# A change to a kernel

A Trainium2 kernel in raw Bass. Each change is traced through the code before it is run; then its result is given, and at the end why.

## The inputs

The reference program's inputs, by name, type and shape:

~~~text
x: float32 [32, 56, 256]
ctx_2048: float32 [32, 1500, 256]
g_xattn: float32 [1]
g_ffn: float32 [1]
L0_xattn_Wq: float32 [256, 256]
L0_xattn_Wk: float32 [256, 256]
L0_xattn_Wv: float32 [256, 256]
L0_ffn_W_gate: float32 [16, 256]
L0_ffn_W_qkv: float32 [768, 256]
~~~

## The kernel

This version passes the check below. Parts that the changes do not touch are left out, as marked.

~~~python
from contextlib import ExitStack
import concourse.bass as bass
from concourse import mybir
F32 = mybir.dt.float32
F32R = mybir.dt.float32r
F16 = mybir.dt.float16
BF16 = mybir.dt.bfloat16
ALU = mybir.AluOpType
ACT = mybir.ActivationFunctionType
AX = mybir.AxisListType
P = 128
B, N, D = 32, 56, 256
M = 1500
H, DH = 32, 8
FH, FD = 16, 16
TILES = 12
MT = M // TILES
PAIRS = B // 2
HALF = 64
IC = D // P
G = 8
HQ = H // 4
SLOTS = ((0, 3), (3, 3), (6, 2))
VW = DH + 1
PAIR_TILES = 2 * TILES
AHEAD_P, AHEAD_T = 3, 5
SEL_W = 4 * VW
SEL_XC = (HQ - 1) * SEL_W
VB = 6
LN_EPS, RMS_EPS = 1e-5, 1e-6
MASKED = -3.0e38
def gated_attention_kernel(nc, x, ctx_in, g_xattn, g_ffn, wq, wk, wv, w_gate, w_qkv, out):
    with ExitStack() as stack:
        def sb(name, shape, dt=F32):
            return stack.enter_context(nc.sbuf_tensor(name, shape, dt))
        def psum(name, shape):
            return stack.enter_context(nc.psum_tensor(name, shape, F32))
        def sem(name):
            return stack.enter_context(nc.semaphore(name))
        S = psum("S", [P, 4, 512])
        PV = psum("PV", [P, 512])
        Y = psum("Y", [P, 512])
        XC = psum("XC", [P, 512])
        XK = psum("XK", [P, 512])
        x_ctx = XC[:, 0:256].rearrange("p (c m) -> p c m", c=IC)
        x_key = XK[:, 0:256].bitcast(F16).rearrange("p (c m) -> p c m", c=4)
        ident = sb("ident", [P, P])
        ident16 = sb("ident16", [P, P], F16)
# ... lines 49 to 53 left out
        gates = sb("gates", [P, 2])
        tg = sb("tg", [P, 2])
        wn_kv = sb("wn_kv", [P, 2, 2, D])
        wn_q = sb("wn_q", [P, 2, D])
        wn_qkv = sb("wn_qkv", [P, 6, D])
        wn_g = sb("wn_g", [FH, D])
        w_hi = sb("w_hi", [P, IC, 2, H, DH], F32R)
        w_lo = sb("w_lo", [P, IC, 2, H, DH], F32R)
        wq_t = sb("wq_t", [P, IC, D])
        wqkv_t = sb("wqkv_t", [P, IC, 3 * D])
        wg_t = sb("wg_t", [P, IC, FH])
        xs = sb("xs", [P, PAIRS + 1, D])
        q_t = sb("q_t", [P, G, PAIRS + 1, P], F16)
        CH = 4
        stats = sb("stats", [P, 2, PAIRS + 1, 6])
        mv = sb("mv", [P, 2, PAIRS, 2])
        ve = sb("ve", [P, 2, PAIRS])
        vln = sb("vln", [P, 2, PAIRS])
        rst = sb("rst", [P, 2, PAIRS])
        nt = sb("nt", [P, CH * H])
        xn = sb("xn", [P, CH, D])
        xn_t = sb("xn_t", [P, CH, IC, P])
        q_sb = sb("q_sb", [P, 2, CH * H, DH])
        q_ms = sb("q_ms", [P, CH * H])
        q_ln = sb("q_ln", [P, CH * H])
        q_r = sb("q_r", [P, CH * H])
        q4 = sb("q4", [P, CH * G, 4, 32], F16)
        cx = sb("cx", [P, 2, TILES, D])
        cth = sb("cth", [P, 2, IC, P], F32R)
        ctl = sb("ctl", [P, 2, IC, P], F32R)
# ... lines 84 to 100 left out
        kt = sb("kt", [P, G, P], F16)
        q_bd = sb("q_bd", [P, 2, G, 4, N], F16)
        prob = sb("prob", [P, 2, H * N])
        q_sq = prob[:, 0, 0:CH * H * DH].rearrange("p (h d) -> p h d", d=DH)
        pvs = sb("pvs", [P, HQ * N])
        got = sb("got", [P, H * VW])
        rden = sb("rden", [P, H])
# ... lines 108 to 130 left out
        pt = sb("pt", [P, 8, P])
        ry = sb("ry", [P, FH])
        yo = sb("yo", [P, FH, FD])
        ld_kv, ld_w, ld_gates, ld_x, ld_pad = map(sem, ("ld_kv", "ld_w", "ld_gates", "ld_x", "ld_pad"))
        s_fill, s_id, s_const, s_wkv, s_wt, s_wc, s_tanh = map(sem, (
            "s_fill", "s_id", "s_const", "s_wkv", "s_wt", "s_wc", "s_tanh"))
        s_dc = sem("s_dc")
        ln_stat, ln_agg, ln_ve, ln_ln, ln_r0, ln_x = map(sem, (
            "ln_stat", "ln_agg", "ln_ve", "ln_ln", "ln_r0", "ln_x"))
        nw = sem("nw")
        q_tr, q_te, q_mm, q_cp, q_sqd, q_msd, q_lnd, q_r0, q_red, q_hat, q_hi, q_lo1, q_lo, q_t4, q_done = map(sem, (
            "q_tr", "q_te", "q_mm", "q_cp", "q_sqd", "q_msd", "q_lnd", "q_r0", "q_red", "q_hat", "q_hi", "q_lo1", "q_lo",
            "q_t4", "q_done"))
# ... lines 144 to 158 left out
            "f_gdif", "f_gexp", "f_kv", "f_rep", "f_t2", "f_kst", "f_ksb", "f_vsb", "f_att", "f_smax", "f_sdif",
            "f_exp"))
        f_t3, f_pt, f_y, f_ry, f_out, f_stored = map(sem, ("f_t3", "f_pt", "f_y", "f_ry", "f_out", "f_stored"))
        def ffn_steps(eng, step):
            for u in range(-4, 2):
                step(u, u)
            with eng.Fori(0, (PAIRS - 6) // 2) as i:
                U = eng.snap(i * 2)
                for u in (2, 3):
                    step(u, U + u)
            for u in range(PAIRS - 4, PAIRS):
                step(u, u)
        def is_tile(t):
            return 0 <= t < PAIRS
        def ffn_store(sp):
            with sp.Fori(0, PAIRS) as t:
                sp.wait_ge(f_out, t + 1)
                for j in range(2):
                    sp.dma_start(out[bass.ds(t * 2 + j, 1)].rearrange("o n d -> (o n) d"),
                                 xs[HALF * j:HALF * j + N, bass.ds(t + 1, 1)].rearrange("p o d -> p (o d)")
                                 ).then_inc(f_stored, 16)
            sp.wait_ge(f_stored, 16 * B)
        def ffn_gpsimd(pool):
            def build_k(T):
                pool.wait_ge(f_kst, T + 1)
# ... lines 184 to 190 left out
        def norm_estimate(act, which):
            act.wait_ge(ln_ve, which + 1)
            nc.scalar.activation(vln[:, which], ve[:, which], ACT.Ln).then_inc(ln_ln, 1)
            act.wait_ge(ln_ln, which + 1)
            nc.scalar.activation(rst[:, which], vln[:, which], ACT.Exp, scale=-0.5).then_inc(ln_r0, 1)
        def newton_step(dve, y, arg, tmp, base):
            nc.vector.tensor_tensor(tmp, y, y, ALU.mult).then_inc(nw, 1)
            dve.wait_ge(nw, base + 1)
            nc.vector.scalar_tensor_tensor(tmp, tmp, -0.5, arg, ALU.mult, ALU.mult).then_inc(nw, 1)
            dve.wait_ge(nw, base + 2)
            nc.vector.scalar_tensor_tensor(y, tmp, 1.5, y, ALU.add, ALU.mult).then_inc(nw, 1)
            dve.wait_ge(nw, base + 3)
        def layer_norm(dve, which, nw_base):
            for t in range(PAIRS):
                dve.wait_ge(ln_stat, which * (PAIRS + 1) + t + 1)
                nc.vector.bn_aggr(mv[:, which, t], stats[:, which, t + 1]).then_inc(ln_agg, 1)
            dve.wait_ge(ln_agg, (which + 1) * PAIRS)
            nc.vector.tensor_scalar(ve[:, which], mv[:, which, :, 1], LN_EPS, None, ALU.add).then_inc(ln_ve, 1)
            dve.wait_ge(ln_r0, which + 1)
            newton_step(dve, rst[:, which], ve[:, which], nt[:, 0:PAIRS], nw_base)
        def normed(dst, which, t):
            tile = bass.ds(t, 1)
            return nc.vector.tensor_scalar(
                dst, xs[:, bass.ds(t + 1, 1)].rearrange("p o d -> p (o d)"), mv[:, which, tile, 0], rst[:, which, tile],
                ALU.subtract, ALU.mult)
        def ffn_scalar(act):
            norm_estimate(act, 1)
            def gate_exp(T):
                act.wait_ge(f_gdif, T + 1)
                nc.scalar.activation(gexp[:], gdif[:], ACT.Exp, accum_out=gsum[:]).then_inc(f_gexp, 1)
# ... lines 221 to 238 left out
            def score_exp(T):
                act.wait_ge(f_sdif, T + 1)
                nc.scalar.activation(pr[:, :, 0:N], sdif[:], ACT.Exp, scale=FD ** -0.5).then_inc(f_exp, 1)
            def q_out(t, T):
                act.wait_ge(f_q, T + 1)
                nc.scalar.copy(qt2[:, t % 2], XK[:, 0:256].rearrange("p (c m) -> p c m", c=2)).then_inc(f_qt, 1)
            def step(u, U):
                if is_tile(u + 3):
                    x_out(U + 3)
                if is_tile(u):
                    probs_out(U)
                if is_tile(u + 2):
                    k_out(u + 2, U + 2)
                if is_tile(u + 1):
                    values(u + 1, U + 1)
                    score_exp(U + 1)
                if is_tile(u + 3):
                    q_out(u + 3, U + 3)
                    gate_exp(U + 3)
            ffn_steps(act, step)
        def ffn_vector(dve):
            layer_norm(dve, 1, 3 + 3 * CH)
            def row(T):
                return xs[:, bass.ds(T + 1, 1)].rearrange("p o d -> p (o d)")
            def gate(t, T):
                logits = XK[:, 256:256 + FH]
                dve.wait_ge(f_q, T + 1)
                dve.wait_ge(f_qt, T + 1)
                nc.vector.tensor_reduce(gmax[:], logits, AX.X, ALU.max).then_inc(f_gate, 1)
                dve.wait_ge(f_gate, T * 6 + 1)
                nc.vector.tensor_scalar(gdif[:], logits, gmax[:], None, ALU.subtract).then_inc(f_gdif, 1)
                nc.vector.scalar_tensor_tensor(gkey[:], logits, gmax[:], first[:], ALU.is_equal, ALU.mult
                                               ).then_inc(f_gate, 1)
                dve.wait_ge(f_gate, T * 6 + 2)
                nc.vector.tensor_reduce(gkmax[:], gkey[:], AX.X, ALU.max).then_inc(f_gate, 1)
                dve.wait_ge(f_gate, T * 6 + 3)
                nc.vector.tensor_scalar(pick[:], gkey[:], gkmax[:], None, ALU.is_equal).then_inc(f_gate, 1)
                dve.wait_ge(f_gate, T * 6 + 4)
                dve.wait_ge(f_proj, T + 1)
                nc.vector.tensor_tensor(kvm[:], Y[:].rearrange("p (e h d) -> p e h d", e=2, h=FH),
                                        pick[:].rearrange("p (e h o) -> p e h o", e=1, o=1)
                                        .broadcast_to((P, 2, FH, FD)), ALU.mult).then_inc(f_gate, 1)
                dve.wait_ge(f_gate, T * 6 + 5)
                nc.vector.tensor_reduce(kvs[:], kvm[:].rearrange("p e h d -> p e d h"), AX.X, ALU.add
# ... lines 283 to 313 left out
            def step(u, U):
                if is_tile(u + 1):
                    centre(u + 1, U + 1)
                if is_tile(u + 4):
                    if u + 4 > 0:
                        dve.wait_ge(f_t1, U + 4)
                    normed(xn2[:], 1, U + 4).then_inc(f_xn, 1)
                if is_tile(u + 3):
                    gate(u + 3, U + 3)
                if is_tile(u):
                    finish(U)
            ffn_steps(dve, step)
        def ffn_tensor(pe):
# ... lines 327 to 377 left out
            def weigh2(t, T):
                pe.wait_ge(f_pt, T + 1)
                pe.wait_ge(f_vsb, T + 1)
                if t > 0:
                    pe.wait_ge(f_out, T)
                for h in range(8):
                    for j in range(2):
                        tail = nc.tensor.matmul(
                            PV[HALF * j:HALF * j + HALF, h * 2 * (FD + 1):(h + 1) * 2 * (FD + 1)],
                            pt[:, h, HALF * j:HALF * j + HALF], vs_bd[:, t % 2, j].rearrange("p h d -> p (h d)"),
                            start=True, stop=True)
                tail.then_inc(f_y, 1)
            def step(u, U):
                if is_tile(u + 1):
                    score2(u + 1, U + 1)
                if is_tile(u + 3):
                    x_transpose(U + 3)
                if is_tile(u):
                    prob_transpose(u, U)
                if is_tile(u + 2):
                    k_transpose(u + 2, U + 2)
                if is_tile(u + 3):
                    project2(u + 3, U + 3)
                if is_tile(u):
                    weigh2(u, U)
            ffn_steps(pe, step)
        def batch_rows(par):
            return slice(HALF * par, HALF * par + N)
        block = stack.enter_context(nc.Block())
        @block.sync
        def _(sp):
            sp.dma_start(wn_kv[:, 0], wk.rearrange("(r p) i -> p r i", p=P)).then_inc(ld_kv, 16)
            sp.dma_start(wn_kv[:, 1], wv.rearrange("(r p) i -> p r i", p=P)).then_inc(ld_kv, 16)
            sp.dma_start(wn_q[:], wq.rearrange("(r p) i -> p r i", p=P)).then_inc(ld_w, 16)
            sp.dma_start(gates[:, 0:1], g_xattn.rearrange("(o a) -> o a", o=1).broadcast_to((P, 1))
                         ).then_inc(ld_gates, 16)
            sp.dma_start(gates[:, 1:2], g_ffn.rearrange("(o a) -> o a", o=1).broadcast_to((P, 1))
                         ).then_inc(ld_gates, 16)
            for j in range(2):
                batch = x.rearrange("(p j) n d -> j n p d", j=2)[j]
                sp.dma_start(xs[HALF * j:HALF * j + N, 1:PAIRS + 1], batch).then_inc(ld_x, 16)
                sp.dma_start(xs[HALF * j + N:HALF * j + HALF, 1:PAIRS + 1], batch[0:HALF - N]).then_inc(ld_x, 16)
            sp.dma_start(wn_qkv[:], w_qkv.rearrange("(r p) i -> p r i", p=P)).then_inc(ld_w, 16)
            sp.dma_start(wn_g[:], w_gate).then_inc(ld_w, 16)
            rows = ctx_in.rearrange("b (p t) d -> b p t d", t=TILES)
            for b in range(2):
                sp.dma_start(cx[MT:P, b], rows[b, 0:P - MT]).then_inc(ld_pad, 16)
                sp.dma_start(cx[0:MT, b], rows[b]).then_inc(ctx_loaded[b], 16)
            with sp.Fori(0, PAIRS - 1) as pair:
                for b in range(2):
                    sp.wait_ge(t1_done, pair * PAIR_TILES + TILES * (b + 1))
                    sp.dma_start(cx[0:MT, b], rows[bass.ds(pair * 2 + (2 + b), 1)].rearrange("o p t d -> (o p) t d")
                                 ).then_inc(ctx_loaded[b], 16)
            sp.wait_ge(t1_done, B * TILES - TILES)
            sp.dma_start(cx[0:MT, 0], rows[0]).then_inc(ctx_loaded[0], 16)
            ffn_store(sp)
        @block.gpsimd
        def _(pool):
            nc.gpsimd.memset(c_eps[:], RMS_EPS)
            nc.gpsimd.memset(c_half[:], -0.5)
            nc.gpsimd.memset(c_three[:], 1.5)
            nc.gpsimd.memset(ident[:], 0.0).then_inc(s_id, 1)
            pool.wait_ge(s_id, 1)
            nc.gpsimd.affine_select(out=ident[:], in_=ident[:], compare_op=ALU.not_equal, fill=1.0, base=0,
                                    pattern=[[-1, P]], channel_multiplier=1).then_inc(s_id, 1)
            nc.gpsimd.memset(causal[:], 0.0).then_inc(s_id, 1)
            pool.wait_ge(s_id, 3)
            nc.gpsimd.affine_select(out=causal[:], in_=causal[:], compare_op=ALU.is_ge, fill=MASKED, base=0,
                                    pattern=[[1, HALF]], channel_multiplier=-1).then_inc(s_id, 1)
            nc.gpsimd.memset(v9[:], 1.0)
            nc.gpsimd.memset(xs[:, 0], 0.0)
            nc.gpsimd.memset(q_t[:, :, PAIRS], 0.0)
            nc.gpsimd.memset(pr[:], 0.0)
            nc.gpsimd.memset(vs_bd[:], 0.0).then_inc(s_fill, 1)
            pool.wait_ge(s_fill, 1)
            for h in range(2):
                tail = nc.gpsimd.memset(vs_bd[HALF * h:HALF * h + HALF, :, :, h, FD], 1.0)
            tail.then_inc(s_fill, 1)
            def build_q(par, pair, g):
                src = q_t[:, g, bass.ds(pair, 1), HALF * par:HALF * par + N]
                nc.gpsimd.tensor_tensor(q_bd[:, par, g], src.broadcast_to((P, 4, N)), mask_q[:], ALU.mult
                                        ).then_inc(qbd_ready, 1)
            def keys_rsqrt(T, k):
                pool.wait_ge(ms_done, T + 1)
                nc.gpsimd.tensor_tensor(kme[:, k % 2], kms[:, k % 2], c_eps[:], ALU.add).then_inc(me_done, 1)
                pool.wait_ge(me_done, T + 1)
                pool.wait_ge(r0_done, T + 1)
                nc.gpsimd.tensor_tensor(kmh[:], kme[:, k % 2], c_half[:], ALU.mult)
                nc.gpsimd.tensor_tensor(kn1[:], kr0[:, k % 2], kr0[:, k % 2], ALU.mult).then_inc(newton, 1)
                pool.wait_ge(newton, T * 4 + 1)
                nc.gpsimd.tensor_tensor(kn2[:], kn1[:], kmh[:], ALU.mult).then_inc(newton, 1)
                pool.wait_ge(newton, T * 4 + 2)
                nc.gpsimd.tensor_tensor(kn3[:], kn2[:], c_three[:], ALU.add).then_inc(newton, 1)
                pool.wait_ge(newton, T * 4 + 3)
                nc.gpsimd.tensor_tensor(kr[:, k % 2], kn3[:], kr0[:, k % 2], ALU.mult).then_inc(newton, 1)
            pool.wait_ge(s_fill, 2)
            pool.wait_ge(s_const, 1)
            pool.wait_ge(q_done, CH)
            for g in range(G):
                build_q(0, 0, g)
            for k in range(AHEAD_P + 1):
                keys_rsqrt(k, k)
            with pool.Fori(0, PAIRS) as pair:
                T0 = pool.snap(pair * PAIR_TILES)
                for k in range(1, PAIR_TILES + 1):
                    keys_rsqrt(T0 + (k + AHEAD_P), k + AHEAD_P)
                    if 2 <= k % TILES < 2 + G:
                        par = k // TILES
                        build_q(1 - par, pair + par, k % TILES - 2)
            ffn_gpsimd(pool)
        @block.scalar
        def _(act):
            act.wait_ge(ld_gates, 32)
            nc.scalar.activation(tg[:], gates[:], ACT.Tanh).then_inc(s_tanh, 1)
            nc.scalar.preload_act_table_set("natural_log_exp_and_others")
            act.wait_ge(s_wt, 1)
            nc.scalar.copy(wq_t[:].rearrange("p c (r o) -> p c r o", r=2),
                           S[:, 2].rearrange("p (c r o) -> p c r o", c=IC, r=2)).then_inc(s_wc, 1)
            for n, bank in enumerate((S[:, 3], Y, XK)):
                nc.scalar.copy(wqkv_t[:, :, n * 256:n * 256 + 256].rearrange("p c (r o) -> p c r o", r=2),
                               bank[:].rearrange("p (c r o) -> p c r o", c=IC, r=2)).then_inc(s_wc, 1)
            nc.scalar.copy(wg_t[:], XC[:, 0:IC * FH].rearrange("p (c o) -> p c o", c=IC)).then_inc(s_wc, 1)
            norm_estimate(act, 0)
            for c in range(CH + 2):
                if 1 <= c <= CH:
                    act.wait_ge(q_msd, c)
                    nc.scalar.activation(q_ln[:], q_ms[:], ACT.Ln).then_inc(q_lnd, 1)
                    act.wait_ge(q_lnd, c)
                    nc.scalar.activation(q_r[:], q_ln[:], ACT.Exp, scale=-0.5).then_inc(q_r0, 1)
                if c < CH:
                    act.wait_ge(q_tr, c + 1)
                    nc.scalar.copy(xn_t[:].rearrange("p (a u) c m -> p a (u c m)", a=2), S[:, 0:2]).then_inc(q_te, 1)
                if c >= 2:
                    act.wait_ge(q_t4, c - 1)
                    for u, bank in enumerate((XC, Y, XK, PV)):
                        tail = nc.scalar.copy(q_t[:, :, (c - 2) * CH + u],
                                              bank[:].bitcast(F16).rearrange("p (g m) -> p g m", g=G))
                    tail.then_inc(q_done, 1)
                if c < CH:
                    act.wait_ge(q_mm, c + 1)
                    if c > 0:
                        act.wait_ge(q_red, c)
                    nc.scalar.activation(q_sq.rearrange("p (a h) d -> p a (h d)", a=2), S[:, 2:4], ACT.Square,
                                         scale=DH ** -0.5).then_inc(q_sqd, 1)
                    nc.scalar.copy(q_sb[:, c % 2].rearrange("p (a h) d -> p a (h d)", a=2), S[:, 2:4]
                                   ).then_inc(q_cp, 1)
            def drain_projection(T, k):
                act.wait_ge(proj_done, T + 1)
                nc.scalar.copy(v9[:, k % VB, 0:H * VW].rearrange("p (h c) -> p h c", c=VW)[:, :, 0:DH],
                               Y[:, 256:512].rearrange("p (h d) -> p h d", d=DH))
                y_keys = Y[:, 0:256].rearrange("p (h d) -> p h d", d=DH)
                nc.scalar.activation(ksq[:, k % 2], y_keys, ACT.Square, scale=DH ** -0.5).then_inc(sq_done, 1)
                if k >= 2:
                    act.wait_ge(khat_done, T - 1)
                nc.scalar.copy(kc[:, k % 2], y_keys).then_inc(y_free, 1)
            def context_hi(T, k):
                act.wait_ge(t1_done, T + 1)
                nc.scalar.copy(cth[:, k % 2], x_ctx).then_inc(cth_ready, 1)
            def keys_estimate(T, k):
                act.wait_ge(me_done, T + 1)
                nc.scalar.activation(kln[:, k % 2], kme[:, k % 2], ACT.Ln).then_inc(kln_done, 1)
                act.wait_ge(kln_done, T + 1)
                nc.scalar.activation(kr0[:, k % 2], kln[:, k % 2], ACT.Exp, scale=-0.5).then_inc(r0_done, 1)
            def exps(T, k, half, scores, done):
                act.wait_ge(scores, T + 1)
# ... lines 543 to 577 left out
        def _(dve):
            for h in range(FH):
                nc.vector.memset(first[:, h:h + 1], float(FH - h))
            dve.wait_ge(s_id, 4)
            nc.vector.tensor_copy(ident16[:], ident[:])
            nc.vector.tensor_reduce(mask4[:], ident[:].rearrange("p (q h d) -> p h q d", q=4, h=4), AX.XY,
                                    ALU.add).then_inc(s_dc, 1)
            nc.vector.tensor_reduce(mask8[:], ident[:].rearrange("p (h d) -> p h d", h=8), AX.X, ALU.add)
            nc.vector.tensor_copy(spread[:], ident[0:HALF, 0:N].rearrange("p (o k) -> p o k", o=1)
                                  .broadcast_to((HALF, 8, N)))
            dve.wait_ge(s_dc, 1)
            nc.vector.tensor_copy(mask_q[:], mask4[:].rearrange("p (h o) -> p h o", o=1).broadcast_to((P, 4, N))
                                  ).then_inc(s_const, 1)
            dve.wait_ge(s_wkv, 1)
            for w in range(2):
                for c in range(IC):
                    for r in range(2):
                        src = S[:, w].rearrange("p (c r h d e) -> p c r e h d", c=IC, r=2, h=8, d=DH)[:, c, r]
                        at = w * 16 + r * 8
                        nc.vector.tensor_copy(w_hi[:, c, :, at:at + 8], src).then_inc(s_dc, 1)
            dve.wait_ge(s_dc, 9)
            for w in range(2):
                for c in range(IC):
                    for r in range(2):
                        src = S[:, w].rearrange("p (c r h d e) -> p c r e h d", c=IC, r=2, h=8, d=DH)[:, c, r]
                        at = w * 16 + r * 8
                        nc.vector.tensor_tensor(w_lo[:, c, :, at:at + 8], src,
                                                w_hi[:, c, :, at:at + 8].bitcast(F32), ALU.subtract
                                                ).then_inc(s_wc, 1)
            dve.wait_ge(ld_x, 64)
            for t in range(PAIRS):
                nc.vector.bn_stats(stats[:, 0, t + 1], xs[:, t + 1]).then_inc(ln_stat, 1)
            layer_norm(dve, 0, 0)
            def rows_normed(c):
                if c > 0:
                    dve.wait_ge(q_tr, c)
                for u in range(CH):
                    tail = normed(xn[:, u], 0, c * CH + u)
                tail.then_inc(ln_x, 1)
            rows_normed(0)
            for c in range(CH + 1):
                if c > 0:
                    dve.wait_ge(q_sqd, c)
                    nc.vector.tensor_reduce(q_ms[:], q_sq, AX.X, ALU.add).then_inc(q_red, 1)
                    dve.wait_ge(q_red, c)
                    nc.vector.tensor_scalar(q_ms[:], q_ms[:], RMS_EPS, None, ALU.add).then_inc(q_msd, 1)
                if c + 1 < CH:
                    rows_normed(c + 1)
                if c > 0:
                    dve.wait_ge(q_r0, c)
                    newton_step(dve, q_r[:], q_ms[:], nt[:], c * 3)
                    dve.wait_ge(q_cp, c)
                    q = q_sb[:, (c - 1) % 2]
                    nc.vector.tensor_tensor(q, q, q_r[:].rearrange("p (h o) -> p h o", o=1)
                                            .broadcast_to((P, CH * H, DH)), ALU.mult).then_inc(q_hat, 1)
                    dve.wait_ge(q_hat, c)
                    if c > 1:
                        dve.wait_ge(q_t4, c - 1)
                    hat = q.rearrange("p (g o h) d -> p g o (h d)", o=1, h=4)
                    nc.vector.tensor_copy(q4[:, :, 0:2], hat.broadcast_to((P, CH * G, 2, 32))).then_inc(q_hi, 1)
                    dve.wait_ge(q_hi, c)
                    nc.vector.tensor_tensor(q4[:, :, 2:3], hat, q4[:, :, 0:1], ALU.subtract).then_inc(q_lo1, 1)
                    dve.wait_ge(q_lo1, c)
                    nc.vector.tensor_copy(q4[:, :, 3], q4[:, :, 2]).then_inc(q_lo, 1)
            def context_lo(T, k):
                dve.wait_ge(cth_ready, T + 1)
                nc.vector.tensor_tensor(ctl[:, k % 2], x_ctx, cth[:, k % 2].bitcast(F32), ALU.subtract
                                        ).then_inc(ctl_ready, 1)
            def keys_ms(T, k):
                dve.wait_ge(sq_done, T + 1)
                nc.vector.tensor_reduce(kms[:, k % 2], ksq[:, k % 2], AX.X, ALU.add).then_inc(ms_done, 1)
            def keys_norm(T, k):
                dve.wait_ge(newton, T * 4 + 4)
                nc.vector.tensor_tensor(khat[:], kc[:, k % 2],
                                        kr[:, k % 2].rearrange("p (h o) -> p h o", o=1).broadcast_to((P, H, DH)),
                                        ALU.mult).then_inc(khat_done, 1)
            hat = khat[:].rearrange("p (g h) d -> p g (h d)", h=4)
            def keys_hi(T, k):
                dve.wait_ge(khat_done, T + 1)
                nc.vector.tensor_copy(kp[:, k % 2, :, 0], hat).then_inc(hi_done, 1)
            def keys_lo(T, k):
                dve.wait_ge(hi_done, T + 1)
# ... lines 660 to 684 left out
            def end_add(par, tile, done):
                rows = batch_rows(par)
                dve.wait_ge(att_done, done)
                row = xs[rows, bass.ds(tile, 1)].rearrange("p o (i l d) -> p (o l) i d", i=4, l=HQ)
                nc.vector.tensor_tensor(row, row, att[rows].rearrange("p (l i) d -> p l i d", i=4), ALU.add
                                        ).then_inc(x1_done, 1)
            def end_stats(tile, done):
                dve.wait_ge(x1_done, done)
                nc.vector.bn_stats(stats[:, 1, bass.ds(tile, 1)].rearrange("p o s -> p (o s)"),
                                   xs[:, bass.ds(tile, 1)].rearrange("p o d -> p (o d)")).then_inc(ln_stat, 1)
# ... lines 695 to 710 left out
                    end_add(par, tile, done)
                if late == 5 and par:
                    end_stats(tile, done)
            dve.wait_ge(q_done, CH)
            nc.vector.memset(PV[:], 1.0).then_inc(pv_done, 1)
            dve.wait_ge(s_tanh, 1)
            context_lo(0, 0)
            context_lo(1, 1)
# ... lines 719 to 739 left out
        @block.tensor
        def _(pe):
            pe.wait_ge(s_id, 4)
            pe.wait_ge(ld_kv, 32)
            for w in range(2):
                for c in range(IC):
                    for r in range(2):
                        tail = nc.tensor.transpose(S[:, w, (c * 2 + r) * P:(c * 2 + r + 1) * P],
                                                   wn_kv[:, w, r, c * P:c * P + P], ident[:])
            tail.then_inc(s_wkv, 1)
            pe.wait_ge(ld_w, 48)
            for c in range(IC):
                for r in range(2):
                    nc.tensor.transpose(S[:, 2, (c * 2 + r) * P:(c * 2 + r + 1) * P], wn_q[:, r, c * P:c * P + P],
                                        ident[:])
            for n, bank in enumerate((S[:, 3], Y, XK)):
                for c in range(IC):
                    for r in range(2):
                        nc.tensor.transpose(bank[:, (c * 2 + r) * P:(c * 2 + r + 1) * P],
                                            wn_qkv[:, 2 * n + r, c * P:c * P + P], ident[:])
            for c in range(IC):
                tail = nc.tensor.transpose(XC[:, c * FH:c * FH + FH], wn_g[:, c * P:c * P + P], ident[0:FH, 0:FH])
            tail.then_inc(s_wt, 1)
            pe.wait_ge(s_wc, 13)
            for c in range(CH + 1):
                if c < CH:
                    pe.wait_ge(ln_x, c + 1)
                    for u in range(CH):
                        for k in range(IC):
                            tail = nc.tensor.transpose(
                                S[:, u // 2, ((u % 2) * IC + k) * P:((u % 2) * IC + k + 1) * P],
                                xn[:, u, k * P:k * P + P], ident[:])
                    tail.then_inc(q_tr, 1)
                    pe.wait_ge(q_te, c + 1)
                    if c > 0:
                        pe.wait_ge(q_cp, c)
                    for u in range(CH):
                        for k in range(IC):
                            tail = nc.tensor.matmul(S[:, 2 + u // 2, (u % 2) * D:(u % 2) * D + D], xn_t[:, u, k],
                                                    wq_t[:, k], start=(k == 0), stop=(k == IC - 1))
                    tail.then_inc(q_mm, 1)
                if c > 0:
                    pe.wait_ge(q_lo, c)
                    if c > 1:
                        pe.wait_ge(q_done, c - 1)
                    for u, bank in enumerate((XC, Y, XK, PV)):
                        for g in range(G):
                            tail = nc.tensor.transpose(bank[:].bitcast(F16)[:, g * P:g * P + P],
                                                       q4[:, u * G + g].rearrange("p a r -> p (a r)"), ident16[:])
                    tail.then_inc(q_t4, 1)
            pe.wait_ge(q_done, CH)
            def context_transpose(T, k):
                tile = k % TILES
                for c in range(IC):
                    tail = nc.tensor.transpose(x_ctx[:, c], cx[:, (k // TILES) % 2, tile, c * P:c * P + P], ident[:])
                tail.then_inc(t1_done, 1)
# ... lines 796 to 880 left out
_INS = ["x", "ctx_2048", "g_xattn", "g_ffn", "L0_xattn_Wq", "L0_xattn_Wk", "L0_xattn_Wv", "L0_ffn_W_gate",
        "L0_ffn_W_qkv"]
def kernel(**inputs):
# ... lines 884 to 889 left out
    for name in _INS:
        a = _np.ascontiguousarray(inputs[name])
        arrays[f"in_{name}_dram"] = a
        args.append(nc.dram_tensor(f"in_{name}_dram", a.shape, _mybir.dt.from_np(a.dtype), kind="ExternalInput").ap())
    args.append(nc.dram_tensor("out_0_dram", (B, N, D), _mybir.dt.float32, kind="ExternalOutput").ap())
# ... lines 895 to 898 left out
~~~

## The check

Each version is built for the chip and then run in the instruction-level simulator with its race detector on. The run must end, and the outputs must be finite and agree with the reference within bounds. A version can fail by a data race, a semaphore race, a deadlock, NaN or inf, wrong values, a read of memory that it has not written, or a refusal by the build. The simulator fills memory that was never written with NaN and refuses most reads of bytes that still belong to an earlier tile.

## Change 1, to the kernel above

~~~diff
--- before.py
+++ after.py
@@ -23,6 +23,8 @@
 SLOTS = ((0, 3), (3, 3), (6, 2))
 VW = DH + 1
 PAIR_TILES = 2 * TILES
+CT = 2
+CHUNKS = PAIRS // CT
 AHEAD_P, AHEAD_T = 3, 5
 SEL_W = 4 * VW
 SEL_XC = (HQ - 1) * SEL_W
@@ -64,20 +66,19 @@
         wg_t = sb("wg_t", [P, IC, FH])
         xs = sb("xs", [P, PAIRS + 1, D])
         q_t = sb("q_t", [P, G, PAIRS + 1, P], F16)
-        CH = 4
         stats = sb("stats", [P, 2, PAIRS + 1, 6])
         mv = sb("mv", [P, 2, PAIRS, 2])
         ve = sb("ve", [P, 2, PAIRS])
         vln = sb("vln", [P, 2, PAIRS])
         rst = sb("rst", [P, 2, PAIRS])
-        nt = sb("nt", [P, CH * H])
-        xn = sb("xn", [P, CH, D])
-        xn_t = sb("xn_t", [P, CH, IC, P])
-        q_sb = sb("q_sb", [P, 2, CH * H, DH])
-        q_ms = sb("q_ms", [P, CH * H])
-        q_ln = sb("q_ln", [P, CH * H])
-        q_r = sb("q_r", [P, CH * H])
-        q4 = sb("q4", [P, CH * G, 4, 32], F16)
+        nt = sb("nt", [P, CT * H])
+        xn = sb("xn", [P, 2, CT, D])
+        xn_t = sb("xn_t", [P, 2, CT, IC, P])
+        q_sb = sb("q_sb", [P, 2, CT * H, DH])
+        q_ms = sb("q_ms", [P, CT * H])
+        q_ln = sb("q_ln", [P, CT * H])
+        q_r = sb("q_r", [P, CT * H])
+        q4 = sb("q4", [P, 2, CT * G, 4, 32], F16)
         cx = sb("cx", [P, 2, TILES, D])
         cth = sb("cth", [P, 2, IC, P], F32R)
         ctl = sb("ctl", [P, 2, IC, P], F32R)
@@ -101,7 +102,7 @@
         kt = sb("kt", [P, G, P], F16)
         q_bd = sb("q_bd", [P, 2, G, 4, N], F16)
         prob = sb("prob", [P, 2, H * N])
-        q_sq = prob[:, 0, 0:CH * H * DH].rearrange("p (h d) -> p h d", d=DH)
+        q_sq = prob[:, 0, 0:2 * CT * H * DH].rearrange("p (b h d) -> p b h d", b=2, d=DH)
         pvs = sb("pvs", [P, HQ * N])
         got = sb("got", [P, H * VW])
         rden = sb("rden", [P, H])
@@ -131,9 +132,11 @@
         pt = sb("pt", [P, 8, P])
         ry = sb("ry", [P, FH])
         yo = sb("yo", [P, FH, FD])
-        ld_kv, ld_w, ld_gates, ld_x, ld_pad = map(sem, ("ld_kv", "ld_w", "ld_gates", "ld_x", "ld_pad"))
-        s_fill, s_id, s_const, s_wkv, s_wt, s_wc, s_tanh = map(sem, (
-            "s_fill", "s_id", "s_const", "s_wkv", "s_wt", "s_wc", "s_tanh"))
+        ld_q, ld_kv, ld_qkv, ld_gates, ld_pad = map(sem, (
+            "ld_q", "ld_kv", "ld_qkv", "ld_gates", "ld_pad"))
+        ld_x = [sem("ld_x0"), sem("ld_x1")]
+        wt_q, wt_kv, wt_qkv, wc_act, wc_kv = map(sem, ("wt_q", "wt_kv", "wt_qkv", "wc_act", "wc_kv"))
+        s_fill, s_id, s_const, s_tanh = map(sem, ("s_fill", "s_id", "s_const", "s_tanh"))
         s_dc = sem("s_dc")
         ln_stat, ln_agg, ln_ve, ln_ln, ln_r0, ln_x = map(sem, (
             "ln_stat", "ln_agg", "ln_ve", "ln_ln", "ln_r0", "ln_x"))
@@ -159,6 +162,17 @@
             "f_gdif", "f_gexp", "f_kv", "f_rep", "f_t2", "f_kst", "f_ksb", "f_vsb", "f_att", "f_smax", "f_sdif",
             "f_exp"))
         f_t3, f_pt, f_y, f_ry, f_out, f_stored = map(sem, ("f_t3", "f_pt", "f_y", "f_ry", "f_out", "f_stored"))
+        def q_steps(eng, step):
+            for c in range(3):
+                step(c, c)
+            with eng.Fori(0, (CHUNKS - 4) // 2) as i:
+                C = eng.snap(i * 2)
+                for c in (3, 4):
+                    step(c, C + c)
+            for c in range(CHUNKS - 1, CHUNKS + 2):
+                step(c, c)
+        def is_chunk(c):
+            return 0 <= c < CHUNKS
         def ffn_steps(eng, step):
             for u in range(-4, 2):
                 step(u, u)
@@ -257,7 +271,7 @@
                     gate_exp(U + 3)
             ffn_steps(act, step)
         def ffn_vector(dve):
-            layer_norm(dve, 1, 3 + 3 * CH)
+            layer_norm(dve, 1, 3 + 3 * CHUNKS)
             def row(T):
                 return xs[:, bass.ds(T + 1, 1)].rearrange("p o d -> p (o d)")
             def gate(t, T):
@@ -401,24 +415,29 @@
                 if is_tile(u):
                     weigh2(u, U)
             ffn_steps(pe, step)
+        def part_banks(c):
+            return (XC, Y) if c % 2 == 0 else (XK, PV)
         def batch_rows(par):
             return slice(HALF * par, HALF * par + N)
         block = stack.enter_context(nc.Block())
         @block.sync
         def _(sp):
+            batches = x.rearrange("(p j) n d -> j n p d", j=2)
+            for part in range(2):
+                at = slice(part * PAIRS // 2, (part + 1) * PAIRS // 2)
+                to = slice(at.start + 1, at.stop + 1)
+                for j in range(2):
+                    sp.dma_start(xs[HALF * j:HALF * j + N, to], batches[j, :, at]).then_inc(ld_x[part], 16)
+                    sp.dma_start(xs[HALF * j + N:HALF * j + HALF, to], batches[j, 0:HALF - N, at]).then_inc(ld_x[part], 16)
+                if part == 0:
+                    sp.dma_start(wn_q[:], wq.rearrange("(r p) i -> p r i", p=P)).then_inc(ld_q, 16)
+                    sp.dma_start(wn_g[:], w_gate).then_inc(ld_q, 16)
+                    for n, g in enumerate((g_xattn, g_ffn)):
+                        sp.dma_start(gates[:, n:n + 1], g.rearrange("(o a) -> o a", o=1).broadcast_to((P, 1))
+                                     ).then_inc(ld_gates, 16)
             sp.dma_start(wn_kv[:, 0], wk.rearrange("(r p) i -> p r i", p=P)).then_inc(ld_kv, 16)
             sp.dma_start(wn_kv[:, 1], wv.rearrange("(r p) i -> p r i", p=P)).then_inc(ld_kv, 16)
-            sp.dma_start(wn_q[:], wq.rearrange("(r p) i -> p r i", p=P)).then_inc(ld_w, 16)
-            sp.dma_start(gates[:, 0:1], g_xattn.rearrange("(o a) -> o a", o=1).broadcast_to((P, 1))
-                         ).then_inc(ld_gates, 16)
-            sp.dma_start(gates[:, 1:2], g_ffn.rearrange("(o a) -> o a", o=1).broadcast_to((P, 1))
-                         ).then_inc(ld_gates, 16)
-            for j in range(2):
-                batch = x.rearrange("(p j) n d -> j n p d", j=2)[j]
-                sp.dma_start(xs[HALF * j:HALF * j + N, 1:PAIRS + 1], batch).then_inc(ld_x, 16)
-                sp.dma_start(xs[HALF * j + N:HALF * j + HALF, 1:PAIRS + 1], batch[0:HALF - N]).then_inc(ld_x, 16)
-            sp.dma_start(wn_qkv[:], w_qkv.rearrange("(r p) i -> p r i", p=P)).then_inc(ld_w, 16)
-            sp.dma_start(wn_g[:], w_gate).then_inc(ld_w, 16)
+            sp.dma_start(wn_qkv[:], w_qkv.rearrange("(r p) i -> p r i", p=P)).then_inc(ld_qkv, 16)
             rows = ctx_in.rearrange("b (p t) d -> b p t d", t=TILES)
             for b in range(2):
                 sp.dma_start(cx[MT:P, b], rows[b, 0:P - MT]).then_inc(ld_pad, 16)
@@ -472,7 +491,7 @@
                 nc.gpsimd.tensor_tensor(kr[:, k % 2], kn3[:], kr0[:, k % 2], ALU.mult).then_inc(newton, 1)
             pool.wait_ge(s_fill, 2)
             pool.wait_ge(s_const, 1)
-            pool.wait_ge(q_done, CH)
+            pool.wait_ge(q_done, CHUNKS)
             for g in range(G):
                 build_q(0, 0, g)
             for k in range(AHEAD_P + 1):
@@ -490,37 +509,40 @@
             act.wait_ge(ld_gates, 32)
             nc.scalar.activation(tg[:], gates[:], ACT.Tanh).then_inc(s_tanh, 1)
             nc.scalar.preload_act_table_set("natural_log_exp_and_others")
-            act.wait_ge(s_wt, 1)
-            nc.scalar.copy(wq_t[:].rearrange("p c (r o) -> p c r o", r=2),
-                           S[:, 2].rearrange("p (c r o) -> p c r o", c=IC, r=2)).then_inc(s_wc, 1)
-            for n, bank in enumerate((S[:, 3], Y, XK)):
-                nc.scalar.copy(wqkv_t[:, :, n * 256:n * 256 + 256].rearrange("p c (r o) -> p c r o", r=2),
-                               bank[:].rearrange("p (c r o) -> p c r o", c=IC, r=2)).then_inc(s_wc, 1)
-            nc.scalar.copy(wg_t[:], XC[:, 0:IC * FH].rearrange("p (c o) -> p c o", c=IC)).then_inc(s_wc, 1)
+            def weights_out(dst, bank):
+                nc.scalar.copy(dst.rearrange("p c (r o) -> p c r o", r=2),
+                               bank.rearrange("p (c r o) -> p c r o", c=IC, r=2)).then_inc(wc_act, 1)
+            act.wait_ge(wt_q, 1)
+            weights_out(wq_t[:], S[:, 3])
+            nc.scalar.copy(wg_t[:], S[:, 2, 0:IC * FH].rearrange("p (c o) -> p c o", c=IC)).then_inc(wc_act, 1)
             norm_estimate(act, 0)
-            for c in range(CH + 2):
-                if 1 <= c <= CH:
-                    act.wait_ge(q_msd, c)
+            act.wait_ge(wt_qkv, 1)
+            for n, bank in enumerate((S[:, 1], XC[:], Y[:])):
+                weights_out(wqkv_t[:, :, n * 256:n * 256 + 256], bank)
+            def step(c, C):
+                if is_chunk(c - 1):
+                    act.wait_ge(q_msd, C)
                     nc.scalar.activation(q_ln[:], q_ms[:], ACT.Ln).then_inc(q_lnd, 1)
-                    act.wait_ge(q_lnd, c)
+                    act.wait_ge(q_lnd, C)
                     nc.scalar.activation(q_r[:], q_ln[:], ACT.Exp, scale=-0.5).then_inc(q_r0, 1)
-                if c < CH:
-                    act.wait_ge(q_tr, c + 1)
-                    nc.scalar.copy(xn_t[:].rearrange("p (a u) c m -> p a (u c m)", a=2), S[:, 0:2]).then_inc(q_te, 1)
-                if c >= 2:
-                    act.wait_ge(q_t4, c - 1)
-                    for u, bank in enumerate((XC, Y, XK, PV)):
-                        tail = nc.scalar.copy(q_t[:, :, (c - 2) * CH + u],
-                                              bank[:].bitcast(F16).rearrange("p (g m) -> p g m", g=G))
+                if is_chunk(c):
+                    act.wait_ge(q_tr, C + 1)
+                    nc.scalar.copy(xn_t[:, c % 2].rearrange("p u c m -> p (u c m)"), S[:, c % 2]).then_inc(q_te, 1)
+                if is_chunk(c - 2):
+                    act.wait_ge(q_t4, C - 1)
+                    for u in range(CT):
+                        tail = nc.scalar.copy(
+                            q_t[:, :, bass.ds((C - 2) * CT + u, 1)].rearrange("p g o m -> p g (o m)"),
+                            part_banks(c)[u][:].bitcast(F16).rearrange("p (g m) -> p g m", g=G))
                     tail.then_inc(q_done, 1)
-                if c < CH:
-                    act.wait_ge(q_mm, c + 1)
-                    if c > 0:
-                        act.wait_ge(q_red, c)
-                    nc.scalar.activation(q_sq.rearrange("p (a h) d -> p a (h d)", a=2), S[:, 2:4], ACT.Square,
-                                         scale=DH ** -0.5).then_inc(q_sqd, 1)
-                    nc.scalar.copy(q_sb[:, c % 2].rearrange("p (a h) d -> p a (h d)", a=2), S[:, 2:4]
-                                   ).then_inc(q_cp, 1)
+                if is_chunk(c):
+                    act.wait_ge(q_mm, C + 1)
+                    if c >= 2:
+                        act.wait_ge(q_red, C - 1)
+                    q = S[:, 2 + c % 2].rearrange("p (h d) -> p h d", d=DH)
+                    nc.scalar.activation(q_sq[:, c % 2], q, ACT.Square, scale=DH ** -0.5).then_inc(q_sqd, 1)
+                    nc.scalar.copy(q_sb[:, c % 2], q).then_inc(q_cp, 1)
+            q_steps(act, step)
             def drain_projection(T, k):
                 act.wait_ge(proj_done, T + 1)
                 nc.scalar.copy(v9[:, k % VB, 0:H * VW].rearrange("p (h c) -> p h c", c=VW)[:, :, 0:DH],
@@ -588,57 +610,58 @@
             dve.wait_ge(s_dc, 1)
             nc.vector.tensor_copy(mask_q[:], mask4[:].rearrange("p (h o) -> p h o", o=1).broadcast_to((P, 4, N))
                                   ).then_inc(s_const, 1)
-            dve.wait_ge(s_wkv, 1)
-            for w in range(2):
-                for c in range(IC):
-                    for r in range(2):
-                        src = S[:, w].rearrange("p (c r h d e) -> p c r e h d", c=IC, r=2, h=8, d=DH)[:, c, r]
-                        at = w * 16 + r * 8
-                        nc.vector.tensor_copy(w_hi[:, c, :, at:at + 8], src).then_inc(s_dc, 1)
-            dve.wait_ge(s_dc, 9)
-            for w in range(2):
-                for c in range(IC):
-                    for r in range(2):
-                        src = S[:, w].rearrange("p (c r h d e) -> p c r e h d", c=IC, r=2, h=8, d=DH)[:, c, r]
-                        at = w * 16 + r * 8
-                        nc.vector.tensor_tensor(w_lo[:, c, :, at:at + 8], src,
-                                                w_hi[:, c, :, at:at + 8].bitcast(F32), ALU.subtract
-                                                ).then_inc(s_wc, 1)
-            dve.wait_ge(ld_x, 64)
             for t in range(PAIRS):
+                if t % (PAIRS // 2) == 0:
+                    dve.wait_ge(ld_x[2 * t // PAIRS], 64)
                 nc.vector.bn_stats(stats[:, 0, t + 1], xs[:, t + 1]).then_inc(ln_stat, 1)
             layer_norm(dve, 0, 0)
-            def rows_normed(c):
-                if c > 0:
-                    dve.wait_ge(q_tr, c)
-                for u in range(CH):
-                    tail = normed(xn[:, u], 0, c * CH + u)
+            def rows_normed(c, C):
+                if c >= 2:
+                    dve.wait_ge(q_tr, C - 1)
+                for u in range(CT):
+                    tail = normed(xn[:, c % 2, u], 0, C * CT + u)
                 tail.then_inc(ln_x, 1)
-            rows_normed(0)
-            for c in range(CH + 1):
-                if c > 0:
-                    dve.wait_ge(q_sqd, c)
-                    nc.vector.tensor_reduce(q_ms[:], q_sq, AX.X, ALU.add).then_inc(q_red, 1)
-                    dve.wait_ge(q_red, c)
+            rows_normed(0, 0)
+            dve.wait_ge(wt_kv, 1)
+            for part in range(2):
+                if part:
+                    dve.wait_ge(s_dc, 9)
+                for w, bank in enumerate((XK, PV)):
+                    for c in range(IC):
+                        for r in range(2):
+                            src = bank[:].rearrange("p (c r h d e) -> p c r e h d", c=IC, r=2, h=8, d=DH)[:, c, r]
+                            at = w * 16 + r * 8
+                            hi, lo = w_hi[:, c, :, at:at + 8], w_lo[:, c, :, at:at + 8]
+                            if part == 0:
+                                nc.vector.tensor_copy(hi, src).then_inc(s_dc, 1)
+                            else:
+                                nc.vector.tensor_tensor(lo, src, hi.bitcast(F32), ALU.subtract).then_inc(wc_kv, 1)
+            def step(c, C):
+                if is_chunk(c - 1):
+                    dve.wait_ge(q_sqd, C)
+                    nc.vector.tensor_reduce(q_ms[:], q_sq[:, (c - 1) % 2], AX.X, ALU.add).then_inc(q_red, 1)
+                    dve.wait_ge(q_red, C)
                     nc.vector.tensor_scalar(q_ms[:], q_ms[:], RMS_EPS, None, ALU.add).then_inc(q_msd, 1)
-                if c + 1 < CH:
-                    rows_normed(c + 1)
-                if c > 0:
-                    dve.wait_ge(q_r0, c)
-                    newton_step(dve, q_r[:], q_ms[:], nt[:], c * 3)
-                    dve.wait_ge(q_cp, c)
+                if is_chunk(c + 1):
+                    rows_normed(c + 1, C + 1)
+                if is_chunk(c - 1):
+                    dve.wait_ge(q_r0, C)
+                    newton_step(dve, q_r[:], q_ms[:], nt[:], C * 3)
+                    dve.wait_ge(q_cp, C)
                     q = q_sb[:, (c - 1) % 2]
                     nc.vector.tensor_tensor(q, q, q_r[:].rearrange("p (h o) -> p h o", o=1)
-                                            .broadcast_to((P, CH * H, DH)), ALU.mult).then_inc(q_hat, 1)
-                    dve.wait_ge(q_hat, c)
-                    if c > 1:
-                        dve.wait_ge(q_t4, c - 1)
+                                            .broadcast_to((P, CT * H, DH)), ALU.mult).then_inc(q_hat, 1)
+                    dve.wait_ge(q_hat, C)
+                    if c >= 3:
+                        dve.wait_ge(q_t4, C - 2)
                     hat = q.rearrange("p (g o h) d -> p g o (h d)", o=1, h=4)
-                    nc.vector.tensor_copy(q4[:, :, 0:2], hat.broadcast_to((P, CH * G, 2, 32))).then_inc(q_hi, 1)
-                    dve.wait_ge(q_hi, c)
-                    nc.vector.tensor_tensor(q4[:, :, 2:3], hat, q4[:, :, 0:1], ALU.subtract).then_inc(q_lo1, 1)
-                    dve.wait_ge(q_lo1, c)
-                    nc.vector.tensor_copy(q4[:, :, 3], q4[:, :, 2]).then_inc(q_lo, 1)
+                    parts = q4[:, (c - 1) % 2]
+                    nc.vector.tensor_copy(parts[:, :, 0:2], hat.broadcast_to((P, CT * G, 2, 32))).then_inc(q_hi, 1)
+                    dve.wait_ge(q_hi, C)
+                    nc.vector.tensor_tensor(parts[:, :, 2:3], hat, parts[:, :, 0:1], ALU.subtract).then_inc(q_lo1, 1)
+                    dve.wait_ge(q_lo1, C)
+                    nc.vector.tensor_copy(parts[:, :, 3], parts[:, :, 2]).then_inc(q_lo, 1)
+            q_steps(dve, step)
             def context_lo(T, k):
                 dve.wait_ge(cth_ready, T + 1)
                 nc.vector.tensor_tensor(ctl[:, k % 2], x_ctx, cth[:, k % 2].bitcast(F32), ALU.subtract
@@ -711,7 +734,7 @@
                     end_add(par, tile, done)
                 if late == 5 and par:
                     end_stats(tile, done)
-            dve.wait_ge(q_done, CH)
+            dve.wait_ge(q_done, CHUNKS)
             nc.vector.memset(PV[:], 1.0).then_inc(pv_done, 1)
             dve.wait_ge(s_tanh, 1)
             context_lo(0, 0)
@@ -740,54 +763,56 @@
         @block.tensor
         def _(pe):
             pe.wait_ge(s_id, 4)
+            def transpose_weights(banks, natural):
+                for n, bank in enumerate(banks):
+                    for c in range(IC):
+                        for r in range(2):
+                            tail = nc.tensor.transpose(bank[:, (c * 2 + r) * P:(c * 2 + r + 1) * P],
+                                                       natural[:, 2 * n + r, c * P:c * P + P], ident[:])
+                return tail
+            pe.wait_ge(ld_q, 32)
+            transpose_weights((S[:, 3],), wn_q)
+            for c in range(IC):
+                tail = nc.tensor.transpose(S[:, 2, c * FH:c * FH + FH], wn_g[:, c * P:c * P + P], ident[0:FH, 0:FH])
+            tail.then_inc(wt_q, 1)
             pe.wait_ge(ld_kv, 32)
-            for w in range(2):
-                for c in range(IC):
-                    for r in range(2):
-                        tail = nc.tensor.transpose(S[:, w, (c * 2 + r) * P:(c * 2 + r + 1) * P],
-                                                   wn_kv[:, w, r, c * P:c * P + P], ident[:])
-            tail.then_inc(s_wkv, 1)
-            pe.wait_ge(ld_w, 48)
-            for c in range(IC):
-                for r in range(2):
-                    nc.tensor.transpose(S[:, 2, (c * 2 + r) * P:(c * 2 + r + 1) * P], wn_q[:, r, c * P:c * P + P],
-                                        ident[:])
-            for n, bank in enumerate((S[:, 3], Y, XK)):
-                for c in range(IC):
-                    for r in range(2):
-                        nc.tensor.transpose(bank[:, (c * 2 + r) * P:(c * 2 + r + 1) * P],
-                                            wn_qkv[:, 2 * n + r, c * P:c * P + P], ident[:])
-            for c in range(IC):
-                tail = nc.tensor.transpose(XC[:, c * FH:c * FH + FH], wn_g[:, c * P:c * P + P], ident[0:FH, 0:FH])
-            tail.then_inc(s_wt, 1)
-            pe.wait_ge(s_wc, 13)
-            for c in range(CH + 1):
-                if c < CH:
-                    pe.wait_ge(ln_x, c + 1)
-                    for u in range(CH):
+            transpose_weights((XK, PV), wn_kv[:].rearrange("p w r i -> p (w r) i")).then_inc(wt_kv, 1)
+            pe.wait_ge(ld_qkv, 16)
+            transpose_weights((S[:, 1], XC, Y), wn_qkv).then_inc(wt_qkv, 1)
+            def step(c, C):
+                if is_chunk(c):
+                    pe.wait_ge(ln_x, C + 1)
+                    if c == 1:
+                        pe.wait_ge(wc_act, 5)
+                    for u in range(CT):
                         for k in range(IC):
-                            tail = nc.tensor.transpose(
-                                S[:, u // 2, ((u % 2) * IC + k) * P:((u % 2) * IC + k + 1) * P],
-                                xn[:, u, k * P:k * P + P], ident[:])
+                            tail = nc.tensor.transpose(S[:, c % 2, (u * IC + k) * P:(u * IC + k + 1) * P],
+                                                       xn[:, c % 2, u, k * P:k * P + P], ident[:])
                     tail.then_inc(q_tr, 1)
-                    pe.wait_ge(q_te, c + 1)
-                    if c > 0:
-                        pe.wait_ge(q_cp, c)
-                    for u in range(CH):
+                    pe.wait_ge(q_te, C + 1)
+                    if c == 0:
+                        pe.wait_ge(wc_act, 2)
+                    if c >= 2:
+                        pe.wait_ge(q_cp, C - 1)
+                    for u in range(CT):
                         for k in range(IC):
-                            tail = nc.tensor.matmul(S[:, 2 + u // 2, (u % 2) * D:(u % 2) * D + D], xn_t[:, u, k],
+                            tail = nc.tensor.matmul(S[:, 2 + c % 2, u * D:u * D + D], xn_t[:, c % 2, u, k],
                                                     wq_t[:, k], start=(k == 0), stop=(k == IC - 1))
                     tail.then_inc(q_mm, 1)
-                if c > 0:
-                    pe.wait_ge(q_lo, c)
-                    if c > 1:
-                        pe.wait_ge(q_done, c - 1)
-                    for u, bank in enumerate((XC, Y, XK, PV)):
+                if is_chunk(c - 1):
+                    pe.wait_ge(q_lo, C)
+                    if c == 2:
+                        pe.wait_ge(wc_kv, 8)
+                    if c >= 3:
+                        pe.wait_ge(q_done, C - 2)
+                    for u in range(CT):
                         for g in range(G):
-                            tail = nc.tensor.transpose(bank[:].bitcast(F16)[:, g * P:g * P + P],
-                                                       q4[:, u * G + g].rearrange("p a r -> p (a r)"), ident16[:])
+                            tail = nc.tensor.transpose(part_banks(c - 1)[u][:].bitcast(F16)[:, g * P:g * P + P],
+                                                       q4[:, (c - 1) % 2, u * G + g].rearrange("p a r -> p (a r)"),
+                                                       ident16[:])
                     tail.then_inc(q_t4, 1)
-            pe.wait_ge(q_done, CH)
+            q_steps(pe, step)
+            pe.wait_ge(q_done, CHUNKS)
             def context_transpose(T, k):
                 tile = k % TILES
                 for c in range(IC):
~~~

### Trace

1. Hunks in diff order.
- Constants: `CT = 2`, `CHUNKS = PAIRS // CT` = 8.
- Buffers: `nt`, `q_ms`, `q_ln`, `q_r` become 64 wide. `xn`, `xn_t`, `q4` gain a parity dimension of 2 with half the tiles each. `q_sb` halves.
- `q_sq` becomes two halves of `prob[:, 0, 0:1024]`.
- Semaphores: `ld_w`, `s_wkv`, `s_wt`, `s_wc` go. `ld_q`, `ld_qkv`, two `ld_x`, `wt_q`, `wt_kv`, `wt_qkv`, `wc_act`, `wc_kv` come.
- `q_steps`, `is_chunk`, `part_banks` are added. The later `layer_norm` base is `3 + 3 * CHUNKS`.
- Sync: `x` is loaded in two parts and the weights are reordered.
- Pool and the later DVE wait: `q_done` to `CHUNKS`.
- ScalarE, VectorE, TensorE: weight evacuation moves to other banks, and the query phase becomes a looped step.

2. Does `q_steps` visit each chunk once? The prologue gives C = 0, 1, 2. `Fori(0, 2)` with `C = i * 2` gives 3, 4, then 5, 6. The epilogue is `range(7, 10)`: 7, 8, 9. The static c in the loop is 3 or 4 and C differs from it by 0 or 2, so parities agree. At c = 3, 4 every `is_chunk(c-2 .. c+1)` is true, and for C = 3..6 the real chunks 1..7 are valid. At 7 no chunk 8 is normed; 8 and 9 only drain. The loop covers all.

3. Loads. `at` is 0:8 then 8:16, and `to` is 1:9 then 9:17. Each part issues four DMAs on its own semaphore, 64 in total. DVE waits `ld_x[2 * t // PAIRS]` at t = 0 (index 0) and t = 8 (index 1) for 64. `batches[j, :, at]` is [56, 8, 256], matching the destination; the padding is [8, 8, 256]. `ld_q` has two DMAs against 32, `ld_kv` two against 32, `ld_qkv` one against 16, `ld_gates` two against 32. All waits ask for the full total, which is the completion the Trainium skill's DMA page requires. The Pool memset of `xs[:, 0]` touches a different row.

4. Weight banks. PE writes wq to `S[:, 3]`, the gate weights to `S[:, 2]`, then kv to XK and PV, then qkv to `S[:, 1]`, XC, Y. ACT reads banks 3 and 2 only after `wt_q`, which is on the last of those transposes. ACT increments `wc_act` 1 and 2 there, then 3, 4, 5 after `wt_qkv`. DVE reads XK and PV after `wt_kv`.
Can PE overwrite a bank still being read? Step 0 writes `S[:, 0]`, which no weight uses, and its matmul into `S[:, 2]` comes after `wc_act` 2, which also covers `wq_t`. Step 1 writes `S[:, 1]`, `S[:, 3]`, XC and Y after `wc_act` 5. Step 2 first writes XK and PV after `wc_kv` 8. DVE makes 2·2·2 = 8 such increments, all behind the hi copies. The old wait of 13 was 5 + 8, so the split accounts for all of it. The first `s_dc` wait of 1 precedes the eight copies, and 1 + 8 = 9 is the second wait.

5. Does startup deadlock? PE's weight section waits only on DMAs and `s_id`. ACT's `norm_estimate` needs `ln_ve` from DVE, which needs `ld_x` only. DVE's `layer_norm` needs `ln_r0` from ACT, which comes after `wt_q`. `rows_normed(0, 0)` runs before `wt_kv` is awaited, and PE reaches `wt_kv` unaided. No cycle.

6. Double-buffered reuse, chunk c against c-2.
- `xn`: `rows_normed(c, C)` waits `q_tr >= C - 1`, the transposes of chunk c-2. For c = 2 that is 1.
- `S[:, c % 2]`: PE waited `q_te` C-1 back in step c-2.
- `xn_t`: ACT waited `q_mm` C-1 in step c-2 before copying chunk c.
- `S[:, 2 + c % 2]`: PE waits `q_cp >= C - 1`; the square sits before that copy in ACT's FIFO.
- `q_sq`: ACT waits `q_red >= C - 1`, the reduce of chunk c-2.
- `q4`: DVE at step c writes chunk c-1, and chunk c-3's transposes raise `q_t4` to C-2, the value awaited.
- XC/Y or XK/PV: PE at step c writes chunk c-1, and chunk c-3's drain raises `q_done` to C-2, the value awaited.

7. `q_sb` has no wait of its own at ACT's copy. Could DVE still be reading chunk c-2 in the same half? ACT at step c begins with `q_msd >= C`. DVE increments that in step c, after step c-1 in which it read chunk c-2's half; DVE had passed `q_hi` and `q_lo1` there, on the readers of `hat`. The same wait protects `q_r`, whose multiply was awaited by `q_hat`. `q_ms` is rewritten only after the previous `q_r0`, which follows ACT's Ln. Closed.

8. Steady state at C = 5 (static 3). ACT waits `q_msd` 5, needing DVE's `q_sqd` 5 from ACT step 4. ACT waits `q_tr` 6, needing `ln_x` 6, which DVE raised in its step 4. It waits `q_t4` 4 from PE step 4, then `q_mm` 6. PE step 5 waits `ln_x` 6, `q_te` 6, `q_cp` 4, then `q_lo` 5 and `q_done` 3. DVE step 5 waits `q_r0` 5, already raised at ACT's head, `q_cp` 5 and `q_t4` 3. Every edge points to an earlier step or an earlier part of the same step, so no cycle. At the end, ACT step 9 waits `q_t4` 8 from PE step 8, and `q_done` reaches 8, the number awaited by Pool, DVE and PE.

9. Newton counters: LN uses 1–3. Chunks use bases 3 to 24, ending at 27. The next base is 3 + 24 = 27. `nt[:, 0:PAIRS]` needs 16 of 64.

10. Shapes and legality. `q` from the S bank is [P, 64, 8], equal to `q_sq[:, c % 2]` and `q_sb[:, c % 2]`. `hat` is [P, 16, 1, 32], broadcast to CT·G = 16. PE reads `u * G + g`, at most 15. ACT writes `q_t` at `(C - 2) * CT + u`, 0 to 15, leaving index 16 to Pool's memset. F16 transposes fill 8·128 elements, one bank, contiguous even runs. Two accumulation groups share a query bank, but u = 0 finishes before u = 1 starts; the Trainium skill's PSUM page warns only about groups open at once. Pool touches no PSUM here. SBUF does not grow.

11. Phase exit. `prob` is reused by the exponentials: ACT's `q_t4` 8 implies `q_lo` 8 and hence `q_red` 8. The DVE memset of PV follows `q_done` 8. PE had passed `wc_act` 5 and `wc_kv` 8, so later readers of `w_hi`, `w_lo`, `wqkv_t`, `wg_t` are covered. The rest of `pe_step`, `dve_step`, `exps` and `ffn_tensor` is left out and is not guessed at.

12. Weighing: no printed step leaves a fault. The riskiest access is ACT's rewrite of a `q_sb` half, closed by `act.wait_ge(q_msd, C)`. Next is the first use of XK and PV by query transposes, closed by `pe.wait_ge(wc_kv, 8)`. The forecast is that the version passes, with a small remainder for left-out lines and the dynamic indices in the new loop.

Verdict before the run: it passes the check (chance of passing: 89 in 100).

### Result

The version passed the check.

## Why change 1 passed

A near version failed with a semaphore race:

~~~text
SemaphoreRace: DVE (I-1720) waits for semaphore $104 ld_x >= 64, which can be met by SP (I-52) (incremented it to 16), SP (I-53) (incremented it to 32), SP (I-54) (incremented it to 48), SP (I-55) (incremented it to 64) and also by SP (I-60) (incremented it to 80), SP (I-61) (incremented it to 96), SP (I-62) (incremented it to 112), SP (I-63) (incremented it to 128): on hardware the wait may pass after either.
~~~

From that version to this one:

~~~diff
--- before.py
+++ after.py
@@ -133,6 +133,7 @@
         ry = sb("ry", [P, FH])
         yo = sb("yo", [P, FH, FD])
-        ld_q, ld_kv, ld_qkv, ld_gates, ld_x, ld_pad = map(sem, (
-            "ld_q", "ld_kv", "ld_qkv", "ld_gates", "ld_x", "ld_pad"))
+        ld_q, ld_kv, ld_qkv, ld_gates, ld_pad = map(sem, (
+            "ld_q", "ld_kv", "ld_qkv", "ld_gates", "ld_pad"))
+        ld_x = [sem("ld_x0"), sem("ld_x1")]
         wt_q, wt_kv, wt_qkv, wc_act, wc_kv = map(sem, ("wt_q", "wt_kv", "wt_qkv", "wc_act", "wc_kv"))
         s_fill, s_id, s_const, s_tanh = map(sem, ("s_fill", "s_id", "s_const", "s_tanh"))
@@ -427,6 +428,6 @@
                 to = slice(at.start + 1, at.stop + 1)
                 for j in range(2):
-                    sp.dma_start(xs[HALF * j:HALF * j + N, to], batches[j, :, at]).then_inc(ld_x, 16)
-                    sp.dma_start(xs[HALF * j + N:HALF * j + HALF, to], batches[j, 0:HALF - N, at]).then_inc(ld_x, 16)
+                    sp.dma_start(xs[HALF * j:HALF * j + N, to], batches[j, :, at]).then_inc(ld_x[part], 16)
+                    sp.dma_start(xs[HALF * j + N:HALF * j + HALF, to], batches[j, 0:HALF - N, at]).then_inc(ld_x[part], 16)
                 if part == 0:
                     sp.dma_start(wn_q[:], wq.rearrange("(r p) i -> p r i", p=P)).then_inc(ld_q, 16)
@@ -612,5 +613,5 @@
             for t in range(PAIRS):
                 if t % (PAIRS // 2) == 0:
-                    dve.wait_ge(ld_x, 64 if t == 0 else 128)
+                    dve.wait_ge(ld_x[2 * t // PAIRS], 64)
                 nc.vector.bn_stats(stats[:, 0, t + 1], xs[:, t + 1]).then_inc(ln_stat, 1)
             layer_norm(dve, 0, 0)
~~~

The change splits the load of `x` in two so that statistics can start on the first eight tiles. The easiest break is the DVE wait for part 0 while part 1 is in flight.

Here `ld_x = [sem("ld_x0"), sem("ld_x1")]`, and each part's four DMAs increment only `ld_x[part]`. `dve.wait_ge(ld_x[2 * t // PAIRS], 64)` asks index 0 at t = 0 and index 1 at t = 8. Since 4 · 16 = 64 is everything that part issues, all four must have completed.

The near version used one `ld_x` and waited `64 if t == 0 else 128`. The message names DVE I-1720 waiting for 64, which SP I-52 to I-55 can meet, and also SP I-60 to I-63. Later DMAs could fill the count before part 0 had landed. The wait for 128 was a full total and is not named.

The rule is in the message, and the Trainium skill's DMA page agrees: two DMAs in flight sharing a semaphore can pass an intermediate wait early, with stale reads observed on trn2. The kernel before the change put four DMAs on `ld_x` and waited once for 64, their total. The pass itself proves nothing about the chip.

The trace in hindsight. The forecast was right. Step 3 decided it: four DMAs per part "on its own semaphore, 64 in total", every wait at a full total.

Step 5 is false where it says `ln_ve` "needs `ld_x` only": DVE's stream first passes `dve.wait_ge(s_id, 4)` and `dve.wait_ge(s_dc, 1)`, and then `ln_agg` 16. These come from Pool or DVE's own earlier work, so no cycle follows.

These counts recompute: `wc_kv` 8, `wc_act` 5, Newton base 27, `q_t4` 8. Step 12 ranked the `q_sb` rewrite riskiest and did not list the split load. Step 11 left the hidden lines of `pe_step`, `dve_step`, `exps` and `ffn_tensor` open; the pass settles that doubt for the simulator.

To carry over. When one load is split into parts awaited separately, check that each wait asks for the full total of every DMA on its semaphore, or that each part has its own semaphore, or that the later part's increments are ordered after the wait or after the increments it counts; otherwise an intermediate count on a shared one can be met by the later part's DMAs.
